# A change to a kernel

A Trainium2 kernel in Tile for eight cores. Each change is traced through the code before it is run; then its result is given, and at the end why.

## The inputs

From the reference program:

~~~python
kernel_name = 'mk_adj_resnorm_d4_adj_r2_6e0825'
~~~

The reference program's inputs, by name, type and shape, before any split over the cores:

~~~text
x: bfloat16 [8, 1024, 64]
adj: bfloat16 [1024, 1024]
L0_gnn_H: bfloat16 [1024, 64]
L0_gnn_W: bfloat16 [64, 64]
L0_gnn_W_ind: bfloat16 [64, 64]
L0_gnn_a_node: bfloat16 [64]
L0_gnn_a_gn: bfloat16 [64]
L0_gnn_a_ge: bfloat16 [64]
L0_gnn_fcW: bfloat16 [64, 128]
L0_gnn_fcb: bfloat16 [128]
L0_gnn_av: bfloat16 [128]
L1_gnn_Wh: bfloat16 [8, 64, 128]
L1_gnn_bh: bfloat16 [8, 128]
L1_gnn_W_out: bfloat16 [1024, 64]
L1_gnn_b_out: bfloat16 [64]
L2_gnn_intervention_value: bfloat16 [1, 64]
L2_gnn_W1: bfloat16 [64, 128]
L2_gnn_b1: bfloat16 [64]
L2_gnn_W2: bfloat16 [64, 64]
L2_gnn_b2: bfloat16 [64]
L3_gnn_W: bfloat16 [64, 64]
L3_gnn_a: bfloat16 [128]
~~~

## The kernel

This version passes the check below. Parts that the changes do not touch are left out, as marked.

~~~python
import numpy as np
import ml_dtypes
import concourse.bass as bass
import concourse.tile as tile
from concourse import mybir
F32 = mybir.dt.float32
BF = mybir.dt.bfloat16
ACT = mybir.ActivationFunctionType
ALU = mybir.AluOpType
AX = mybir.AxisListType
_N_CORES = 8
_GROUPS = [list(range(8))]
_SLOTS = 12
_NEG = -1.0e30
def input_shard_spec():
    return {"x": (("core_a", "core_b", "hbm"), None, None)}
def _windows():
    w = (1.0 + np.arange(1024)) ** -0.5
    w = w / w.mean()
    p = np.clip(0.00390625 * w[:, None] * w[None, :], 0.0, 1.0)
    np.fill_diagonal(p, 1.0)
    pg = np.stack([1.0 - np.prod(1.0 - p[g * 64:(g + 1) * 64], axis=0) for g in range(16)])
# ... lines 23 to 34 left out
    off = np.concatenate([[0], np.cumsum(nb)]) * 128
    return ([int(v) for v in nb], [int(v) for v in nbg], lo.tolist(), wid.tolist(),
            [int(v) for v in top], [int(v) for v in off[:-1]], int(off[-1]))
_NB, _NBG, _LO, _WID, _TOP, _OFF, _SLT = _windows()
_WMAX = max(128, max(max(w) for w in _WID[:4]))
_OKN = 651
_ALL = 127.5
def _constants():
    idx = np.arange(128)
    tri = np.tile(np.triu(np.ones((64, 64), np.float32)), (2, 1))
# ... lines 45 to 49 left out
    iota = np.tile(np.arange(256, dtype=np.float32), (128, 1))
# ... lines 51 to 55 left out
    for k, v in parts.items():
        offs[k] = (n, n + v.shape[1])
        cols.append(v)
        n += v.shape[1]
    return np.ascontiguousarray(np.concatenate(cols, 1)), offs
def kernel(tc, ins, outs):
    _emit(tc, ins, outs, None)
def _emit(tc, ins, outs, dbg):
    nc = tc.nc
    V, S, G, T = nc.vector, nc.scalar, nc.gpsimd, nc.tensor
    def mm(out, lhsT, rhs, start=True, stop=True):
        return T.matmul(out, lhsT, rhs, start=start, stop=stop, skip_group_check=True)
    from contextlib import ExitStack
    with ExitStack() as ctx:
        cp = ctx.enter_context(tc.sbuf_pool(name="consts", bufs=1))
        wp = ctx.enter_context(tc.sbuf_pool(name="work", bufs=1))
        rp = ctx.enter_context(tc.sbuf_pool(name="rot", bufs=2))
        pp = ctx.enter_context(tc.psum_pool(name="psum", bufs=1))
        def pa(name):
            return pp.tile([128, 1024], F32, name=name, tag="A", bufs=2)
        def pb(shape, name, dt=F32):
            return pp.tile(shape, dt, name=name, tag="B", bufs=3)
        def pc_(shape, name, dt=F32):
            return pp.tile(shape, dt, name=name, tag="C", bufs=1)
        home = {}
        def sb(shape, name, dt=BF, tag=None, pool=wp):
            tag = tag or name
            return home.setdefault(tag, pool).tile(shape, dt, name=name, tag=tag)
        def cb(shape, name, dt=BF, tag=None):
            return sb(shape, name, dt, tag, cp)
        S.preload_act_table_set("exp_and_others")
        cnp, coff = _constants()
        cst_d = nc.inline_tensor(cnp.astype(ml_dtypes.bfloat16), name="kconst")
        cst = cb([128, cnp.shape[1]], "cst")
        def cc(k, p0=0, p1=128):
            a, b = coff[k]
            return cst[p0:p1, a:b]
        def load(shape, name, src, eng=None, dt=BF):
            t_ = cb(shape, name, dt)
            (eng or nc.sync).dma_start(out=t_[:], in_=src)
            return t_
        col = lambda k: ins[k][:].rearrange("(p o) -> p o", o=1)
        row = lambda k: ins[k][:].rearrange("(o f) -> o f", o=1).to_broadcast([128, 64])
# ... lines 99 to 122 left out
        lod = nc.inline_tensor(np.tile(np.concatenate([np.array(_LO, np.float32).T.reshape(-1),
# ... lines 124 to 130 left out
        adjT = cb([128, 8, 1024], "adjT")
        QQ = cb([128, 8, 2, 8, 64], "QQ")
        for mt in range(8):
            nc.sync.dma_start_transpose(out=adjT[:, mt, :], in_=ins["adj"][:, mt * 128:(mt + 1) * 128])
        rep_d = nc.inline_tensor(np.tile(np.eye(64), (1, 8)).astype(ml_dtypes.bfloat16), name="krep")
        for hf in range(2):
            r = slice(64 - hf * 64, 128 - hf * 64)
            nc.sync.dma_start(out=QQ[r, :, hf, :, :].rearrange("p t h j -> p t (h j)"),
                              in_=rep_d[:, :][:, None, :].to_broadcast([64, 8, 512]))
        bo = load([128, 64], "bo", row("L1_gnn_b_out"), nc.gpsimd)
        iv = load([64, 1], "iv", ins["L2_gnn_intervention_value"][0, :].rearrange("(p o) -> p o", o=1), nc.gpsimd)
        W1 = load([64, 128], "W1", ins["L2_gnn_W1"][:, :], nc.gpsimd)
        W2 = cb([64, 2, 64], "W2")
        nc.gpsimd.dma_start(out=W2[:, 0, :], in_=ins["L2_gnn_W2"][:, :])
        b1 = cb([128, 1], "b1")
        nc.gpsimd.dma_start(out=b1[0:64, :], in_=col("L2_gnn_b1"))
        nc.gpsimd.dma_start(out=b1[64:128, :], in_=col("L2_gnn_b1"))
        b2 = load([64, 1], "b2", col("L2_gnn_b2"), nc.gpsimd)
        b2B = load([128, 64], "b2B", row("L2_gnn_b2"), nc.gpsimd)
        W3 = load([64, 64], "W3", ins["L3_gnn_W"][:, :], nc.gpsimd)
        a3 = load([64, 2], "a3", ins["L3_gnn_a"][:].rearrange("(o p) -> p o", p=64), nc.gpsimd)
        ones = cb([128, 128], "ones")
        G.memset(ones[:], 1.0)
        okt = cb([128, _OKN], "okt")
        okn = [0]
        def okay(src, op, val, eng=None):
            sh = list(src.shape)
            n = int(np.prod(sh[1:]))
            o = okt[0:sh[0], okn[0]:okn[0] + n]
            if len(sh) == 3:
                o = o.rearrange("p (a b) -> p a b", a=sh[1])
            elif len(sh) == 4:
                o = o.rearrange("p (a b c) -> p a b c", a=sh[1], b=sh[2])
            (eng or G).tensor_scalar(o, src, val, None, op)
            okn[0] += n
        navc = cb([128, 1], "navc")
        V.tensor_scalar(navc[:], fca[:, 1:2], -1.0, None, ALU.mult)
        fcbf = cb([128, 1], "fcbf", F32)
        V.tensor_copy(fcbf[:], fca[:, 0:1])
        pidx4 = cb([128, 1], "pidx4", F32)
        V.tensor_scalar(pidx4[:], cc("pidx"), 4.0, None, ALU.add)
        eps = cb([128, 1], "eps", F32)
        V.memset(eps[:], 1e-5)
        def layernorm(pre, outs_, parts=2, ordered=False):
            n = 8 // parts
            for i in range(parts):
                c = slice(i * n, i * n + n)
                st = rp.tile([128, n, 6], F32, name="ln_st", tag="ln_st")
                ag = rp.tile([128, n, 2], F32, name="ln_ag", tag="ln_ag")
                for t in range(n):
                    V.bn_stats(st[:, t, :], pre[:, i * n + t, :])
                for t in range(n):
                    V.bn_aggr(ag[:, t, :], st[:, t, :])
                lnv = rp.tile([128, n], F32, name="ln_ln", tag="ln_ln")
                with tc.issue_after(rstd_i.ins) if ordered and i else ExitStack():
                    S.activation(lnv[:], ag[:, :, 1], ACT.Ln, bias=eps[:])
                rstd = rp.tile([128, n], F32, name="ln_rstd", tag="ln_rstd")
                rstd_i = S.activation(rstd[:], lnv[:], ACT.Exp, scale=-0.5)
                cent = rp.tile([128, n, 64], F32, name="ln_cent", tag="ln_cent")
                V.tensor_tensor(cent[:], pre[:, c, :], ag[:, :, 0:1].to_broadcast([128, n, 64]), ALU.subtract)
                for eng, o in outs_:
                    eng.tensor_tensor(o[:, c, :], cent[:], rstd[:, :, None].to_broadcast([128, n, 64]), ALU.mult)
        ps = pb([64, 1024], "ps_xT", BF)
        for t in range(8):
            T.transpose(ps[:, t * 128:(t + 1) * 128], xn[:, t, :], I128)
        xT = cb([64, 1024], "xT")
        S.activation(xT[:], ps[:], ACT.Copy)
        maskN = cb([128, 8, 2, 64], "maskN")
        V.tensor_scalar(maskN[:, :, 0, :], Hn[:], 0.0, None, ALU.is_gt)
        V.tensor_copy(maskN[:, :, 1, :], maskN[:, :, 0, :])
        ps = pb([128, 512], "ps_mT", BF)
        for t in range(8):
            T.transpose(ps[(t // 4) * 64:(t // 4) * 64 + 64, (t % 4) * 128:(t % 4) * 128 + 128], maskN[:, t, 0, :], I128)
        maskP = cb([128, 512], "maskP")
        V.tensor_copy(maskP[:], ps[:])
        ps = pb([64, 64], "ps_wt", BF)
        T.transpose(ps[:], Wx[:, 0:64], I64)
        WT = cb([64, 64], "WT")
        V.tensor_copy(WT[:], ps[:])
        ps = pb([64, 2], "ps_wa")
        mm(ps[:], WT[:], avec[:])
        V.tensor_copy(Wx[:, 64:66], ps[:])
        bg = tc.high_priority(-4000)
        bg.__enter__()
        pct = pc_([128, 8, 16], "ps_cnt")
        for t in range(8):
            for mt in range(8):
                mm(pct[:, mt, t * 2:t * 2 + 2], adjN[:, t, mt * 128:(mt + 1) * 128], cc("half"))
        mem = sb([128, 8, 16], "mem")
        V.tensor_scalar(mem[:], pct[:], 1.0, None, ALU.min)
        prk_ = pc_([128, 8, 16], "ps_rank")
        for mt in range(8):
            mm(prk_[:, mt, :], cc("triu"), mem[:, mt, :], start=mt == 0, stop=False)
        for mt in range(7):
            mm(prk_[:, mt + 1:8, :], ones[:], mem[:, mt:mt + 1, :].to_broadcast([128, 7 - mt, 16]), start=False)
        key = sb([128, 8, 16], "rkey", F32)
        V.tensor_tensor(key[:], prk_[:], mem[:], ALU.mult)
        V.tensor_tensor(key[:], key[:], lot[:, 0:128].rearrange("p (a g) -> p a g", g=16), ALU.subtract)
        kl = sb([128, 8, 8, 2], "kl")
        V.tensor_copy(kl[:].rearrange("p t m g -> p m t g"), key[:].rearrange("p m (t g) -> p m t g", g=2))
        iotaW = cb([128, _WMAX, 16], "iotaW")
        G.tensor_copy(iotaW[:], cc("iota")[:, 1:_WMAX + 1][:, :, None].to_broadcast([128, _WMAX, 16]))
        LN = cb([128, 2, _SLT], "LN")
        negc = cb([128, 1], "negc", F32)
        V.memset(negc[:], _NEG)
        for t in range(8):
            for hf in range(2):
# ... lines 238 to 242 left out
        def selectors(t):
            W = max(_WID[t])
            if t < 4:
# ... lines 246 to 250 left out
                Sel[t] = [[sel[:, 0:_WID[t][mt], 2 * mt + hf] for hf in range(2)] for mt in range(8)]
                return
            sel = cb([128, sum(_WID[t]), 2], f"sel{t}")
            sl = []
            o = 0
            for mt in range(8):
                W = _WID[t][mt]
# ... lines 258 to 276 left out
        we = sb([128, 8], "we", F32)
        S.activation(we[:].rearrange("p (a t) -> p a t", a=2), sl0[:], ACT.Exp)
        hN = cb([128, 8, 65], "hN")
        S.activation(hN[:].rearrange("p (a t) f -> p a t f", a=2)[:, :, :, 0:64], phv[:, :, :, 0:64], ACT.Copy)
# ... lines 281 to 290 left out
        for hf in range(2):
            r = slice(hf * 64, hf * 64 + 64)
            mm(pcum[r, :], tri[r, :], maskP[r, :])
        rden = sb([128, 1], "rden", F32)
# ... lines 295 to 298 left out
        ex = sb([128, 64], "ex", F32)
        S.activation(ex[:], aggn[:, 1, :], ACT.Exp)
        yN = cb([128, 8, 65], "yN")
        S.activation(yN[:, :, 0:64], psy[:], ACT.Copy)
        G.memset(yN[:, :, 64:65], 1.0)
        keyP = cb([128, 512], "keyP")
        V.tensor_tensor(keyP[:], pcum[:], maskP[:], ALU.mult)
        V.tensor_scalar(ex[:], ex[:], 1.0, -1.0, ALU.min, ALU.add)
        heN = sb([128, 64], "heN")
        V.tensor_tensor(heN[:], ex[:], aggn[:, 1, :], ALU.max)
# ... lines 309 to 320 left out
        t1 = sb([128, 128], "t1")
        S.activation(t1[:], pst[:], ACT.Tanh, bias=fcbf[:])
        OHs = cb([128, 4, 512], "OHs")
        for k in range(3):
# ... lines 325 to 327 left out
        wb = gw[:, 1:2]
        S.activation(wb, pse[:], ACT.Exp)
        pcn = pa("ps_cumN")
        pcnv = pcn[:].rearrange("p (a c) -> p a c", a=2)[:, :, 0:256].rearrange("p a (t e) -> p a t e", t=4)
        for t in range(8):
            r = slice((t // 4) * 64, (t // 4) * 64 + 64)
            mm(pcnv[:, t // 4, t % 4, :], maskP[r, (t % 4) * 128:(t % 4) * 128 + 128], tri[r, :])
        keyN = cb([128, 8, 66], "keyN")
        V.tensor_tensor(keyN[:, :, 0:64].rearrange("p (a t) e -> p a t e", a=2), pcnv,
                        maskN[:, :, 0, :].rearrange("p (a t) e -> p a t e", a=2), ALU.mult)
        rem = sb([128, 8], "rem")
        V.tensor_scalar(rem[:].rearrange("p (a t) -> p a t", a=2), pcnv[:, :, :, 63], 3.0, 0.0, ALU.subtract, ALU.max)
        pbs = pb([128, 8], "ps_base")
        mm(pbs[:], cc("tris"), rem[:])
# ... lines 342 to 371 left out
        bg.__enter__()
        g1, g2 = tc.issue_after(dve_gate.ins), tc.issue_after(pe_gate.ins)
        g1.__enter__()
        g2.__enter__()
# ... lines 376 to 383 left out
        V.tensor_tensor(W0[:], WhT[:, :, None, :].to_broadcast([128, 8, 2, 64]),
                        WhT[:, :, 63:64, None].to_broadcast([128, 8, 2, 64]), ALU.subtract)
        Wb = sb([128, 8, 2, 64], "Wb", BF, "G2")
        V.tensor_copy(Wb[:], W0[:])
# ... lines 388 to 401 left out
        B2 = cb([128, 8, 64], "B2")
        S.activation(B2[:], ps[:], ACT.Copy, scale=0.01)
        def gather(out, t, lhs, bk, swap=False):
            started = set()
            for mt in range(8):
                W = _WID[t][mt]
                for hf in range(2):
                    lo = _LO[2 * t + hf][mt]
                    x0, x1_ = max(lo, bk * 512), min(lo + W, bk * 512 + 512)
                    if x0 < x1_:
                        o = (64 - hf * 64) if swap else hf * 64
                        mm(out[o:o + 64, x0 - bk * 512:x1_ - bk * 512], lhs(mt, hf),
                           Sel[t][mt][hf][:, x0 - lo:x1_ - lo], start=hf not in started, stop=False)
                        started.add(hf)
        def neg(t):
            for bk in range((_NB[t] + 3) // 4):
                pn = pc_([128, 512], "ps_N")
                gather(pn, t, lambda mt, hf: adjT[:, mt, t * 128 + hf * 64:t * 128 + hf * 64 + 64], bk, True)
                for hf in range(2):
                    r = slice(64 - hf * 64, 128 - hf * 64)
                    n = min(_TOP[2 * t + hf] - bk * 512, 512)
                    o = _OFF[t] + bk * 512
                    if n > 0:
                        S.activation(LN[r, hf, o:o + n], pn[r, 0:n], ACT.Identity, scale=-_NEG, bias=negc[r, :])
        for t in (0, 1, 4, 5):
            neg(t)
# ... lines 428 to 433 left out
        for hf in range(2):
            r = slice(hf * 64, hf * 64 + 64)
            mm(plv[:, hf, :, 0:3], I128, hN[:, hf * 4:hf * 4 + 4, 64:65].to_broadcast([128, 4, 3]), stop=False)
            for t in range(4):
                mm(plv[:, hf, t, 3:4], OHn[:, :, hf * 4 + t], hN[:, hf * 4 + t, 64:65], start=False, stop=False)
        for t in range(4):
            for k in range(4):
                for hf in range(2):
                    r = slice(hf * 64, hf * 64 + 64)
                    mm(pgw[:, hf, t, k, :], OHs[r, k, t * 128:(t + 1) * 128], gw[r, :], start=False)
        betaf = sb([128, 8, 4], "betaf", F32)
        beta = sb([128, 8, 4], "beta")
        S.activation(betaf[:].rearrange("p (a t) k -> p a t k", a=2), plv, ACT.Tanh, scale=0.5)
        V.tensor_scalar(beta[:], betaf[:], 0.5, 0.5, ALU.mult, ALU.add)
        U = cb([128, 8, 65, 4], "U")
# ... lines 449 to 452 left out
        for t2 in range(4):
            pD = pa("ps_D")
            pDv = pD[:].rearrange("p (a b k f) -> p a b k f", a=2, b=2, k=4)
            for a in range(2):
                t = t2 * 2 + a
                r = slice((t // 4) * 64, (t // 4) * 64 + 64)
                mm(pDv[:, a, 0, 0:3, :], I128, hN[:, t:t + 1, 0:64].to_broadcast([128, 3, 64]), stop=False)
                mm(pDv[:, a, 0, 3, :], OHn[:, :, t], hN[:, t, 0:64], start=False, stop=False)
                for k in range(4):
                    mm(pDv[:, a, :, k, :], OHs[r, k, (t % 4) * 128:(t % 4) * 128 + 128],
                       aggn[r, :, :].rearrange("p a f -> p (a f)"), start=False)
            tq = slice(t2 * 2, t2 * 2 + 2)
            DA = rp.tile([128, 2, 2, 64, 4], BF, name="DA", tag="P", bufs=3)
            after = tc.issue_after(E_i[t2 - 2].ins) if t2 >= 2 else ExitStack()
            with after:
                S.activation(DA[:].rearrange("p a b f k -> p (a b) k f"), pDv.rearrange("p a b k f -> p (a b) k f"),
                             ACT.Copy)
            z = rp.tile([128, 2, 64, 4], BF, name="z", tag="z")
            V.tensor_tensor(z[:], DA[:, :, 0], beta[:, tq, None, :].to_broadcast([128, 2, 64, 4]), ALU.mult)
            V.tensor_tensor(z[:], z[:], DA[:, :, 1], ALU.add)
            E = rp.tile([128, 2, 64, 4], BF, name="E", tag="E")
# ... lines 474 to 538 left out
            pre = sb([128, 8, 64], "pre", F32, "pre")
            pre_gate = V.tensor_tensor(pre[:], pm[:], q0[:], ALU.add)
            return pre, pre_gate, q0_i
        pre, pre_gate, q0_i = pair_attention(pair, True)
# ... lines 543 to 555 left out
        def turn(a):
            for t in range(a * 4, a * 4 + 4):
                for hf in range(2):
                    r = slice(hf * 64, hf * 64 + 64)
                    g = T.transpose(ps[r, t, :], xa[r, t, :], eye[r, hf * 64:hf * 64 + 64])
            V.tensor_copy(xaX[:, a * 4:a * 4 + 4, :], ps[:, a * 4:a * 4 + 4, :])
            return g
        def query(t):
# ... lines 564 to 568 left out
            prod = rp.tile([128, 8, 64], BF, name="prod", tag="prod")
# ... lines 570 to 578 left out
        def keys(t):
            keys_x(t)
            keys_v(t)
        def keys_x(t):
            for bk in range((_NB[t] + 3) // 4):
                px = pc_([128, 512], "ps_x")
                gather(px, t, lambda mt, hf: xa[:, mt, :], bk)
                for hf in range(2):
                    r = slice(hf * 64, hf * 64 + 64)
                    n = min(_TOP[2 * t + hf] - bk * 512, 512)
                    o = _OFF[t] + bk * 512
                    if n > 0:
                        V.tensor_copy(LN[r, hf, o:o + n], px[r, 0:n])
        def keys_v(t):
            lst = [(b, hf) for b in range(_NB[t]) for hf in range(2) if b < _NBG[2 * t + hf]]
            for c in range(0, len(lst), 8):
                part = lst[c:c + 8]
                pv = pb([128, 8, 64], "ps_V")
                for i, (b, hf) in enumerate(part):
                    mm(pv[:, i, :], LN[:, hf, _OFF[t] + b * 128:_OFF[t] + (b + 1) * 128], eye[:, hf * 64:hf * 64 + 64])
                o = (_OFF[t] // 128) * 2 + c
                g = V.tensor_copy(Vs[:].rearrange("p b a f -> p (b a) f")[:, o:o + len(part), :], pv[:, 0:len(part), :])
            return g
# ... lines 602 to 618 left out
        def scores(t, u):
            pS = pa("ps_S")
            for i, (hf, b) in enumerate(u):
                q = slice(_OFF[t] + b * 128, _OFF[t] + (b + 1) * 128)
                mm(pS[:, i * 512:(i + 1) * 512], LN[:, hf, q], QQ[:, t, hf, :, :].rearrange("p h j -> p (h j)"))
            P = rp.tile([128, 1024], BF, name="P", tag="P", bufs=3)
            n = len(u) * 512
            S.activation(P[:, 0:n], pS[:, 0:n], ACT.Exp)
            return P
        def values(t, u, last, P):
            first = t not in pU
            if first:
                pU[t] = pb([128, 4, 2, 64], "ps_U")
            for i, (hf, b) in enumerate(u):
                for hp in range(4):
                    mm(pU[t][:, hp, hf, :], P[:, i * 512 + hp * 128:i * 512 + hp * 128 + 128],
                       Vs[:, _OFF[t] // 128 + b, hf, :], start=first and i == 0 and hp == 0, stop=False)
        def hidden(t):
            pu = pU.pop(t)
            V.reciprocal(rhA[:, t], pu[:, :, :, 63])
            un = rp.tile([128, 4, 2, 64], BF, name="un", tag="z")
            V.tensor_tensor(un[:], pu[:], rhA[:, t, :, :, None].to_broadcast([128, 4, 2, 64]), ALU.mult)
            pt = pb([128, 512], "ps_uT", BF)
            for hp in range(4):
                T.transpose(pt[:, hp * 128:hp * 128 + 128], un[:, hp, :, :].rearrange("p a f -> p (a f)"), I128)
            ut = rp.tile([128, 8, 64], BF, name="ut", tag="E")
            V.tensor_copy(ut[:].rearrange("p h j -> p (h j)"), pt[:])
            return t, ut
        def hidden2(t, ut):
# ... lines 648 to 653 left out
            R = rp.tile([128, 8, 2, 64], BF, name="R", tag="R", bufs=2)
# ... lines 655 to 666 left out
        HK = cb([66, 1024], "HK", BF, "OHn")
        HQ = cb([66, 1024], "HQ", BF, "OHp")
        G.memset(V2[:, :, 64:65], 1.0)
        G.memset(HK[64:66, :], 1.0)
        def out_prologue(t0, t1):
# ... lines 672 to 677 left out
            hx = rp.tile([128, n, 66], BF, name="hx", tag="prod")
# ... lines 679 to 687 left out
        def out_scores(nh, m2):
            pS = pa("ps_S2")
            cols = slice(nh * 512, nh * 512 + 512)
            for i in range(2):
                mt = 2 * m2 + i
                mm(pS[:, i * 512:i * 512 + 512], HK[:, mt * 128:(mt + 1) * 128], HQ[:, cols], stop=False)
                mm(pS[:, i * 512:i * 512 + 512], I128, negT[:, mt, cols], start=False)
            P = rp.tile([128, 2, 512], BF, name="P", tag="P", bufs=3)
            S.activation(P[:].rearrange("p a b -> p (a b)"), pS[:], ACT.Exp)
            return nh, m2, P
        pO = {}
        def out_values(nh, m2, P):
            if nh not in pO:
                pO[nh] = pb([128, 4, 65], "ps_O")
            for i in range(2):
                mt = 2 * m2 + i
                for t in range(4):
                    mm(pO[nh][:, t, :], P[:, i, t * 128:(t + 1) * 128], V2[:, mt, :],
                       start=m2 == 0 and i == 0 and t == 0, stop=mt == 7)
        def keep_warm(n):
            pw = pc_([128, 512], "ps_warm")
            for _ in range(n):
                mm(pw[:], I128, adjT[:, 0, 0:512])
# ... lines 711 to 713 left out
        def out_finish(a):
            c = slice(a * 4, a * 4 + 4)
            V.reciprocal(ro[:, c], pO[a][:, :, 64])
            V.tensor_tensor(oo[:, c, :], pO[a][:, :, 0:64], ro[:, c, None].to_broadcast([128, 4, 64]), ALU.mult)
            V.scalar_tensor_tensor(oo[:, c, :], oo[:, c, :], 0.01, oo[:, c, :], ALU.mult, ALU.max)
            V.tensor_tensor(pre1[:, c, :], oo[:, c, :], x1[:, c, :], ALU.add)
# ... lines 720 to 723 left out
        def finish_hidden():
            hidden2(*hid)
            for at, a, b in ((4, 0, 4), (6, 4, 7), (7, 7, 8)):
                if hid[0] == at:
                    out_prologue(a, b)
        for i, (t, u, last) in enumerate(units):
            P = scores(t, u)
# ... lines 731 to 765 left out
        with tc.issue_after(xa_gate.ins), tc.issue_after(xx_gate.ins):
# ... lines 767 to 803 left out
            V.tensor_copy(wa3[:], ps[:, 0:128])
        with tc.high_priority(-200), tc.issue_after(xa_gate.ins):
            kw = sb([128, 8, 16], "kw", F32, "pd_")
            G.tensor_tensor(kw[:], key[:], lot[:, 128:256].rearrange("p (a g) -> p a g", g=16), ALU.subtract)
            okay(kw[:], ALU.is_le, 0.0)
            km = sb([128, 8, 16], "km", F32, "ps_")
            G.tensor_tensor(km[:], key[:], mem[:], ALU.mult)
            G.tensor_tensor(km[:], km[:], mem[:], ALU.subtract)
            okay(km[:], ALU.is_ge, 0.0)
            okay(we[:], ALU.is_lt, 1e25)
# ... lines 814 to 830 left out
        def fill(n):
            for _ in range(n):
                mm(pbin[:, 192:508], I128, adjT[:, 0, 0:316], start=False, stop=False)
        def binary(i0, i1):
            for i in range(i0, i1):
                dd = Db[i // 8][:, (i % 8) * 128:(i % 8 + 1) * 128]
                mm(pbin[:, 0:128], dd, dd, start=i == 0, stop=i == 63)
        binary(0, 24)
        for t in range(8):
            for h2 in range(4):
                for hf in range(2):
                    o = 128 + t * 8 + h2 * 2 + hf
                    mm(pbin[:, o:o + 1], QQ[:, t, hf, 2 * h2:2 * h2 + 2, :].rearrange("p h j -> p (h j)"),
                       eye[:, hf * 64 + 63:hf * 64 + 64], start=False, stop=False)
        pre = pre1
        x2 = cb([128, 8, 64], "x2", F32)
        xb2 = cb([128, 8, 64], "xb2")
        layernorm(pre[:], [(V, xb2[:]), (G, x2[:])])
        if dbg is not None and "x2" in dbg:
            nc.sync.dma_start(out=dbg["x2"][:, :].rearrange("(t p) f -> p t f", p=128), in_=x2[:])
        x2c_i, v_i = [None], [None]
        def layer2(x2, xb2):
# ... lines 853 to 857 left out
            for step in range(3):
                ph = [pb([128, 256], "ps_h2") for _ in range(2)]
                u = rp.tile([128, 2, 2, 2, 64], BF, name="u", tag="z")
                def gathered(tiles, c, first=False, last=False):
                    for i, mt in enumerate(tiles):
                        for hf in range(2):
                            st = first if isinstance(first, bool) else first[hf]
                            mm(ph[c][hf * 64:hf * 64 + 64, :], u[:, (mt % 4) // 2, mt // 4, mt % 2, :],
                               adjT[:, mt, hf * 512 + c * 256:hf * 512 + c * 256 + 256],
                               start=st and i == 0, stop=last and i == len(tiles) - 1)
                def rectified(c):
                    hT[c] = rp.tile([128, 256], BF, name="hT", tag="E")
                    S.activation(hT[c][:], ph[c][:], ACT.Relu, bias=(b1f if step == 0 else b1e)[:])
                if step == 0:
                    pua = pa("ps_u")
                    pu = [pua[:, k * 512:k * 512 + 256].rearrange("p (t f) -> p t f", t=4) for k in range(2)]
                    for a in range(2):
                        cols = slice(a * 512, a * 512 + 512)
                        own = slice(a * 64, a * 64 + 64)
                        for t in range(a * 4, a * 4 + 4):
                            for k in range(1 + a):
                                T.transpose(ps[k * 64:k * 64 + 64, t * 128:(t + 1) * 128], xb2[:, t, :], I128)
                        fill((3, 3)[a])
                        rows = slice(0, 64 + 64 * a)
                        V.tensor_copy(vT[rows, cols], ps[rows, cols])
                        if a == 0:
# ... lines 884 to 892 left out
                        for c in range(2):
                            gathered(range(a * 4, a * 4 + 4), c, (False, a == 0), a == 1)
                            if a == 1:
                                rectified(c)
                else:
                    hs = list(hT)
                    for q in range(2):
                        pua = pa("ps_u")
                        for t in range(2):
                            for k in range(2):
                                r = slice(k * 64, k * 64 + 64)
                                mm(pua[:, k * 512 + t * 64:k * 512 + t * 64 + 64], hs[q][r, t * 128:t * 128 + 128],
                                   L2M[r, 1, :])
                        V.tensor_tensor(u[:, q], pua[:].rearrange("p (k c) -> p k c", k=2)[:, :, 0:128].rearrange(
                            "p k (t f) -> p k t f", t=2), uc[:, None, None, :].to_broadcast([128, 2, 2, 64]), ALU.add)
                        for k in range(2):
                            r = slice(k * 64, k * 64 + 64)
                            mm(ph[q][r, :], L2M[r, 0, :], hs[q][r, :], start=q == 0, stop=False)
                        for c in range(2):
                            gathered([q * 2, q * 2 + 4, q * 2 + 1, q * 2 + 5], c, q == 0 and c == 1, q == 1)
                            if q == 1:
                                rectified(c)
            pvs = [pb([128, 4, 64], "ps_v") for _ in range(2)]
            for q in range(2):
                for t in range(2):
                    for k in range(2):
                        r = slice(k * 64, k * 64 + 64)
                        v_i[0] = mm(pvs[k][:, q * 2 + t, :], hT[q][r, t * 128:t * 128 + 128], L2T[r, 2, :])
            pre = sb([128, 8, 64], "pre2", F32, "pre")
            for a in range(2):
                V.tensor_tensor(pre[:, a * 4:a * 4 + 4, :], pvs[a][:], x2c[:, a * 4:a * 4 + 4, :], ALU.add)
            return pre
        pre = layer2(x2, xb2)
        adjP = negT
        with tc.high_priority(-200), tc.issue_after(x2c_i[0].ins):
            for mt in (1, 3, 0, 2, 4, 5, 6, 7):
                G.tensor_copy(adjP[:, mt, :].rearrange("m (t p) -> m t p", t=8),
                              adjT[:, mt, :].rearrange("m (p t) -> m t p", t=8))
        with tc.issue_after(v_i[0].ins):
            binary(24, 64)
        bin_ = sb([128, 128], "bin_", F32, "pd_")
        with tc.high_priority(-100):
            V.tensor_tensor(bin_[:], pbin[:, 0:128], I128, ALU.mult)
            okay(bin_[:], ALU.is_le, 0.0)
        xb3 = cb([128, 8, 64], "xb3", BF, "maskP")
        layernorm(pre[:], [(V, xb3[:])])
        if dbg is not None and "x3" in dbg:
            d3 = sb([128, 8, 64], "d3", F32, "fc")
            V.tensor_copy(d3[:], xb3[:])
# ... lines 942 to 950 left out
        for a in range(2):
            c = slice(a * 512, a * 512 + 512)
            for t in range(a * 4, a * 4 + 4):
                T.transpose(ps[:, t * 128:(t + 1) * 128], xb3[:, t, :], I128)
# ... lines 955 to 959 left out
            if a == 0:
                S.activation(R3v[:, 0:64, :], pe1v[:, 0:64, :], ACT.Exp, scale=0.8)
            fill((0, 0)[a])
        E2 = sb([128, 8], "E2", F32)
        S.activation(E2[:].rearrange("p (a t) -> p a t", a=2), pwv[:, :, :, 64], ACT.Exp)
        S.activation(R3v[:, 64:128, :], pe1v[:, 64:128, :], ACT.Exp, scale=0.8)
        F2 = sb([128, 8], "F2", F32)
        S.activation(F2[:].rearrange("p (a t) -> p a t", a=2), pwv[:, :, :, 64], ACT.Exp, scale=0.2)
        nF2 = sb([128, 8], "nF2", F32)
        V.tensor_scalar(nF2[:], F2[:], -1.0, None, ALU.mult)
        e12 = sb([128, 2, 4, 2], "e12", F32)
        S.activation(e12[:], pwv[:, :, :, 64:66], ACT.Square)
        okay(e12[:], ALU.is_lt, 900.0)
        with tc.high_priority(-400):
            okay(rhA[:].rearrange("p t a b -> p t (a b)"), ALU.is_lt, 1e31)
            okay(rhA[:].rearrange("p t a b -> p t (a b)"), ALU.is_gt, 1e-30)
# ... lines 976 to 984 left out
        FW = sb([128, 8, 65], "FW", BF, "keyN")
# ... lines 986 to 990 left out
        x3r = sb([128, 8, 64], "x3r", F32, "fd")
        with tc.high_priority(-60):
            S.activation(x3r[:], px[:], ACT.Copy)
        pO = [pb([128, 4, 65], "ps_O3") for _ in range(2)]
# ... lines 995 to 997 left out
        for mt in (1, 3, 5, 7):
            Ps[mt] = sb([128, 1024], f"P3_{mt}", BF, {1: "pairT", 3: "R2", 5: "G1", 7: "G2"}[mt])
            S.activation(Ps[mt][:], R3[:], ACT.Relu, scale=E2[:, mt:mt + 1], bias=nF2[:, mt:mt + 1])
            if split[mt] is G:
                G.tensor_tensor(Ps[mt][:], Ps[mt][:], adjP[:, mt, :], ALU.mult)
        opened = []
        def linear(tiles):
            for m in tiles:
                for t in range(8):
                    mm(pO[t // 4][:, t % 4, :], adjP[:, m, t * 128:(t + 1) * 128], FW[:, m, :],
                       start=not opened and t % 4 == 0, stop=False)
                opened.append(m)
        linear([1, 3])
        for i, mt in enumerate(order):
            if mt not in split:
                Ps[mt] = rp.tile([128, 1024], BF, name="P3", tag="R" if mt == 6 else "P", bufs=2 if mt == 6 else 3)
                V.tensor_scalar(Ps[mt][:], R3[:], E2[:, mt:mt + 1], F2[:, mt:mt + 1], ALU.mult, ALU.max)
            if split.get(mt) is not G:
                V.tensor_tensor(Ps[mt][:], Ps[mt][:], adjP[:, mt, :], ALU.mult)
            P3v = Ps[mt][:].rearrange("m (t p) -> m t p", t=8)
            for t in range(8):
                mm(pO[t // 4][:, t % 4, :], P3v[:, t, :], Wh3[:, mt, :], start=False, stop=i == 7)
            linear(([5], [7], [], [], [], [], [], [])[i])
        assert okn[0] == _OKN, okn
        spare = sb([128, 1], "spare")
        S.activation(spare[:], pbin[:, 192:193], ACT.Copy)
        oks = sb([128, 1], "oks", F32)
        S.activation(okt[:], okt[:], ACT.Copy, accum_out=oks[:])
        okl = sb([128, 9], "okl")
        G.tensor_scalar(okl[:, 8:9], oks[:], _OKN - 0.5, None, ALU.is_gt)
        r3 = sb([128, 8], "r3", F32)
        o3 = sb([128, 8, 64], "o3", F32, "fa")
        for a in range(2):
            V.reciprocal(r3[:, a * 4:a * 4 + 4], pO[a][:, :, 64])
        V.tensor_scalar(okl[:, 0:8], r3[:], 1e20, None, ALU.is_lt)
        if dbg is not None and "ok" in dbg:
            nc.sync.dma_start(out=dbg["ok"][:, :], in_=okt[:])
        okm = sb([128, 1], "okm")
        V.tensor_reduce(okm[:], okl[:], axis=AX.X, op=ALU.min)
        pok = pbin[:, 511:512]
        mm(pok, ones[:], okm[:])
        bad = sb([128, 1], "bad", mybir.dt.int32)
        V.tensor_scalar(bad[:], pok, _ALL, None, ALU.is_lt)
        pre3 = sb([128, 8, 64], "pre3", F32, "Vs")
        e3 = sb([128, 8, 64], "e3", F32, "fb")
        q3 = sb([128, 8, 64], "q3", F32, "fc")
        for a in range(2):
            c = slice(a * 4, a * 4 + 4)
            V.tensor_tensor(o3[:, c, :], pO[a][:, :, 0:64], r3[:, c, None].to_broadcast([128, 4, 64]), ALU.mult)
            S.activation(e3[:, c, :], o3[:, c, :], ACT.Exp)
            V.scalar_tensor_tensor(q3[:, c, :], o3[:, c, :], 0.0, x3r[:, c, :], ALU.max, ALU.add)
            V.scalar_tensor_tensor(pre3[:, c, :], e3[:, c, :], 1.0, q3[:, c, :], ALU.min, ALU.add)
        def slow():
            def gat_rows(KT, hN_, D, nt, An):
                pS = pa("ps_gs")
                for c in range(2):
                    mm(pS[:, c * 512:c * 512 + 512], KT[:, nt * 128:nt * 128 + 128], KT[:, c * 512:c * 512 + 512])
                sc = sb([128, 1024], "gs_s", F32, "sel0")
                V.tensor_tensor(sc[:], pS[:], An[:, nt, :], ALU.mult)
                zz = sb([128, 1024], "gs_z", BF, "sel2")
                V.tensor_scalar(zz[:], sc[:], 0.0, -1e16, ALU.is_equal, ALU.mult)
                V.tensor_tensor(sc[:], sc[:], zz[:], ALU.add)
                return attend(sc, [hN_[:, mt, 0:D] for mt in range(8)], D)
            def attend(sc, vals, D):
                mx = sb([128, 1], "gs_m", F32)
                V.reduce_max(mx[:], sc[:], axis=AX.X)
                V.tensor_scalar(mx[:], mx[:], -1.0, None, ALU.mult)
                den = sb([128, 1], "gs_d", F32)
                Pf = rp.tile([128, 1024], BF, name="Pf", tag="P", bufs=3)
                S.activation(Pf[:], sc[:], ACT.Exp, bias=mx[:], accum_out=den[:])
                pt = pb([128, 1024], "ps_gT", BF)
                for mt in range(8):
                    T.transpose(pt[:, mt * 128:mt * 128 + 128], Pf[:, mt * 128:mt * 128 + 128], I128)
                PT = rp.tile([128, 1024], BF, name="PT", tag="P", bufs=3)
                V.tensor_copy(PT[:], pt[:])
                pn = pb([128, 128], "ps_gn")
                for mt in range(8):
                    mm(pn[:, 0:D], PT[:, mt * 128:mt * 128 + 128], vals[mt], start=mt == 0, stop=mt == 7)
                rd = sb([128, 1], "gs_r", F32)
                V.reciprocal(rd[:], den[:])
                return pn, rd
            def turned(tiles, name, tag, n=64):
                pt = pb([n, 1024], "ps_tu", BF)
                for t in range(8):
                    T.transpose(pt[:, t * 128:t * 128 + 128], tiles[t], I128)
                o = cb([n, 1024], name, BF, tag)
                V.tensor_copy(o[:], pt[:])
                return o
            def elu(dst, src, tmp):
                V.tensor_scalar(tmp, src, 0.0, None, ALU.min)
                S.activation(tmp, tmp, ACT.Exp)
                V.tensor_scalar(dst, src, 0.0, None, ALU.max)
                V.scalar_tensor_tensor(dst, tmp, -1.0, dst, ALU.add, ALU.add)
            def masked(dst, sc, mk, neg_, tmp):
                V.tensor_scalar(tmp, mk, 1.0, neg_, ALU.subtract, ALU.mult)
                V.tensor_tensor(dst, sc, mk, ALU.mult)
                V.tensor_tensor(dst, dst, tmp, ALU.add)
            def rows_of(view):
                An = cb([128, 8, 1024], "An", BF, "adjN")
                for t in range(8):
                    pt = pb([128, 1024], "ps_An", BF)
                    for mt in range(8):
                        T.transpose(pt[:, mt * 128:mt * 128 + 128], view(t, mt), I128)
                    V.tensor_copy(An[:, t, :], pt[:])
                return An
            An = rows_of(lambda t, mt: adjT[:, mt, t * 128:t * 128 + 128])
            xTs = turned([xn[:, t, :] for t in range(8)], "xTs", "xT")
# ... lines 1105 to 1120 left out
            den = sb([128, 1], "gs_d", F32)
            S.activation(tm[:], sl[:], ACT.Exp, bias=mx[0:64], accum_out=den[0:64])
            rd = sb([128, 1], "gs_r", F32)
            V.reciprocal(rd[0:64], den[0:64])
# ... lines 1125 to 1129 left out
            alT = rp.tile([128, 8, 64], BF, name="s_alT", tag="z")
# ... lines 1131 to 1142 left out
            for t in range(8):
                mm(pg_[:], alT[:, t, :], hs[:, t, 0:64], start=t == 0, stop=t == 7)
            ag = sb([64, 64], "s_ag")
            V.tensor_copy(ag[:], pg_[:])
            agf = sb([64, 64], "s_agf", F32, "gej")
            V.tensor_copy(agf[:], pg_[:])
# ... lines 1149 to 1152 left out
            V.tensor_copy(heb[:, 0, :], hef[:])
            V.tensor_copy(heb[:, 1, :], ag[:])
            pt = pb([64, 3, 128], "ps_sT", BF)
            T.transpose(pt[:, 0, 0:64], heb[:, 0, :], I64)
# ... lines 1157 to 1163 left out
            ts = sb([128, 64], "s_ts", BF, "heT")
            S.activation(ts[:], pp_[:, 0, :], ACT.Tanh, bias=fcbf[:])
            avB = sb([128, 128], "s_avB", BF, "t1")
            V.tensor_copy(avB[:], fca[:, 1:2].to_broadcast([128, 128]))
# ... lines 1168 to 1172 left out
            for e0 in range(0, 64, 16):
                pS = pa("ps_sB")
                for e in range(16):
                    ec = sb([64, 128], "s_ec", BF, "heb")
                    V.tensor_copy(ec[:], eye[0:64, e0 + e:e0 + e + 1].to_broadcast([64, 128]))
                    mm(pS[:, e * 64:e * 64 + 64], ec[:], ag[:])
                V.tensor_copy(agB[:, e0:e0 + 16, :].rearrange("p e f -> p (e f)"), pS[:])
            gs = sb([128, 8, 64], "s_g", F32, "fa")
            for t in range(8):
# ... lines 1182 to 1187 left out
                den = sb([128, 1], "gs_d", F32)
                S.activation(lc[:], lc[:], ACT.Exp, bias=mx[:], accum_out=den[:])
                rd = sb([128, 1], "gs_r", F32)
                V.reciprocal(rd[:], den[:])
                V.tensor_scalar(lc[:], lc[:], rd[:], None, ALU.mult)
                S.activation(lt[:], sg[:, 1, :], ACT.Tanh, scale=0.5, bias=hg[:, t:t + 1])
                V.tensor_scalar(lt[:], lt[:], 0.5, 0.5, ALU.mult, ALU.add)
                for c in range(4):
                    es = slice(c * 16, c * 16 + 16)
                    dm = sb([128, 2, 16, 64], "s_d", F32, "LN")
                    d, m = dm[:, 0], dm[:, 1]
                    V.tensor_tensor(d, hs[:, t:t + 1, 0:64].to_broadcast([128, 16, 64]), agB[:, es, :], ALU.subtract)
                    V.tensor_tensor(d, d, lt[:, es, None].to_broadcast([128, 16, 64]), ALU.mult)
                    V.tensor_tensor(d, d, agB[:, es, :], ALU.add)
# ... lines 1202 to 1205 left out
                    if c == 0:
                        V.tensor_copy(gs[:, t, :], gp[:])
                    else:
                        V.tensor_tensor(gs[:, t, :], gs[:, t, :], gp[:], ALU.add)
            ys = cb([128, 8, 65], "s_y", BF, "U")
# ... lines 1211 to 1215 left out
            prs = rp.tile([128, 8, 2, 64], BF, name="s_pair", tag="E")
# ... lines 1217 to 1227 left out
            xas = cb([128, 8, 64], "s_xa", BF, "xa")
            layernorm(pre_s[:], [(V, xas[:]), (G, x1s[:])])
            xT1 = turned([xas[:, t, :] for t in range(8)], "s_xT1", "xT")
            hacc = sb([128, 8, 64], "s_hacc", F32, "fa")
            V.memset(hacc[:], 0.0)
            with tc.For_i(0, 8, 1) as h:
                whs = sb([64, 128], "s_wh", BF, "t1")
                V.tensor_copy(whs[:], Wh[:, bass.ds(h, 1), :].rearrange("p o d -> p (o d)"))
# ... lines 1236 to 1268 left out
            hTo = turned([hbs[:, t, :] for t in range(8)], "s_hTo", "xT")
            pre_s = sb([128, 8, 64], "s_pre1", F32, "pre")
            for nt in range(8):
                pn, rd = gat_rows(hTo, hbs, 64, nt, An)
# ... lines 1273 to 1277 left out
            xb2s = cb([128, 8, 64], "s_xb2", BF, "xb2")
            layernorm(pre_s[:], [(V, xb2s[:]), (G, x2s[:])])
            pre_s = layer2(x2s, xb2s)
            xb3s = cb([128, 8, 64], "s_xb3", BF, "maskP")
            layernorm(pre_s[:], [(V, xb3s[:])])
            xT3 = turned([xb3s[:, t, :] for t in range(8)], "s_xT3", "xT")
            An3 = rows_of(lambda t, mt: adjT[:, mt, :].rearrange("m (p t) -> m t p", t=8)[:, t, :])
            wa2 = sb([64, 128], "s_wa2", BF, "t1")
            V.tensor_copy(wa2[:], W3T[:, 64:65].to_broadcast([64, 128]))
            w3s = rp.tile([128, 8, 64], BF, name="s_w3", tag="z")
            pw_ = pb([128, 8, 64], "ps_s4")
            for t in range(8):
                mm(pw_[:, t, :], xT3[:, t * 128:t * 128 + 128], W3T[:, 0:64])
            V.tensor_copy(w3s[:], pw_[:])
            x3v_ = xT3[:].rearrange("f (p t) -> f t p", t=8)
            pe_ = pb([128, 8], "ps_s5")
            px_ = pb([128, 8, 64], "ps_s6", BF)
            for t in range(8):
                mm(pe_[:, t:t + 1], x3v_[:, t, :], W3T[:, 65:66])
                T.transpose(px_[:, t, :], x3v_[:, t, :], I64)
            e1s = sb([128, 8], "s_e1", F32)
            V.tensor_copy(e1s[:], pe_[:])
            x3s = sb([128, 8, 64], "s_x3", F32, "fd")
            V.tensor_copy(x3s[:], px_[:])
            oS = sb([128, 8, 64], "s_o3", F32, "fa")
            for t in range(8):
                pS = pa("ps_s7")
                for c in range(2):
                    mm(pS[:, c * 512:c * 512 + 512], wa2[:], xT3[:, c * 512:c * 512 + 512])
                sc = sb([128, 1024], "s_sc3", F32, "sel0")
                V.tensor_scalar(sc[:], pS[:], e1s[:, t:t + 1], None, ALU.add)
                V.scalar_tensor_tensor(sc[:], sc[:], 0.2, sc[:], ALU.mult, ALU.max)
                m3 = sb([128, 1024], "s_m3", BF, "sel2")
                V.tensor_scalar(m3[:], An3[:, t, :], 0.0, None, ALU.is_gt)
                tm3 = sb([128, 1024], "s_tm3", F32, "LN")
                masked(sc[:], sc[:], m3[:], 9e15, tm3[:])
                pn, rd = attend(sc, [w3s[:, mt, :] for mt in range(8)], 64)
                V.tensor_scalar(oS[:, t, :], pn[:, 0:64], rd[:], None, ALU.mult)
            es_ = sb([128, 8, 64], "s_es", F32, "fb")
            elu(oS[:], oS[:], es_[:])
            V.tensor_tensor(pre3[:], oS[:], x3s[:], ALU.add)
        redo = nc.values_load(bad[0:1, 0:1], min_val=0, max_val=1)
        xo = cb([128, 512], "xo")
        with tc.If(redo > 0, preferred_fallthrough_block=False) as arm:
            slow()
            layernorm(pre3[:], [(V, xo[:].rearrange("p (t f) -> p t f", t=8))], ordered=True)
        with arm.Else():
            layernorm(pre3[:], [(V, xo[:].rearrange("p (t f) -> p t f", t=8))], ordered=True)
        if dbg is not None:
            nc.sync.dma_start(out=dbg["o"][:, :].rearrange("(p t) f -> p (t f)", p=128), in_=xo[:])
            return
        ov = outs[0][:, :, :].rearrange("r (p t) f -> p r (t f)", p=128)
        ev = [QQ[:, 2 * i:2 * i + 2].rearrange("p t a h j -> p (t a h j)").rearrange("p (r f) -> p r f", r=8)
              for i in range(2)]
        with tc.collective(replica_groups=_GROUPS, shared_outs=ev, sems=2) as cl:
            for i in range(2):
                cl.remote_dma_broadcast_einops(ev[i], xo[:, i * 256:i * 256 + 256], remote_sem=cl.sems[i],
                                               repeat="R p f -> S p R f")
            for i in range(2):
                cl.wait_inc(cl.sems[i], 16, acquire=[ev[i]])
        for i in range(2):
            nc.sync.dma_start(out=ov[:, :, i * 256:i * 256 + 256], in_=ev[i])
~~~

## The check

Each version is built for the chip and then run in the instruction-level simulator with its race detector on. The run must end, and the outputs must be finite and agree with the reference within bounds. A version can fail by a data race, a semaphore race, a deadlock, NaN or inf, wrong values, a read of memory that it has not written, or a refusal by the build. The simulator fills memory that was never written with NaN and refuses most reads of bytes that still belong to an earlier tile. Tile gives a tile its slot at its first write; tiles of one tag take their slots in the order in which the code first writes them, while other ready work may be reordered; a deadlock over slots is found when the kernel is built.

## Change 1, to the kernel above

~~~diff
--- before.py
+++ after.py
@@ -173,23 +173,29 @@
         V.memset(eps[:], 1e-5)
         def layernorm(pre, outs_, parts=2, ordered=False):
             n = 8 // parts
+            last = None
             for i in range(parts):
-                c = slice(i * n, i * n + n)
-                st = rp.tile([128, n, 6], F32, name="ln_st", tag="ln_st")
-                ag = rp.tile([128, n, 2], F32, name="ln_ag", tag="ln_ag")
-                for t in range(n):
-                    V.bn_stats(st[:, t, :], pre[:, i * n + t, :])
-                for t in range(n):
-                    V.bn_aggr(ag[:, t, :], st[:, t, :])
-                lnv = rp.tile([128, n], F32, name="ln_ln", tag="ln_ln")
-                with tc.issue_after(rstd_i.ins) if ordered and i else ExitStack():
-                    S.activation(lnv[:], ag[:, :, 1], ACT.Ln, bias=eps[:])
-                rstd = rp.tile([128, n], F32, name="ln_rstd", tag="ln_rstd")
-                rstd_i = S.activation(rstd[:], lnv[:], ACT.Exp, scale=-0.5)
-                cent = rp.tile([128, n, 64], F32, name="ln_cent", tag="ln_cent")
-                V.tensor_tensor(cent[:], pre[:, c, :], ag[:, :, 0:1].to_broadcast([128, n, 64]), ALU.subtract)
-                for eng, o in outs_:
-                    eng.tensor_tensor(o[:, c, :], cent[:], rstd[:, :, None].to_broadcast([128, n, 64]), ALU.mult)
+                cent, rstd, last = centred(pre, i * n, n, last if ordered else None)
+                scaled(cent, rstd, i * n, n, outs_)
+        def centred(pre, t0, n, after=None):
+            c = slice(t0, t0 + n)
+            st = rp.tile([128, n, 6], F32, name="ln_st", tag="ln_st")
+            ag = rp.tile([128, n, 2], F32, name="ln_ag", tag="ln_ag")
+            for t in range(n):
+                V.bn_stats(st[:, t, :], pre[:, t0 + t, :])
+            for t in range(n):
+                V.bn_aggr(ag[:, t, :], st[:, t, :])
+            lnv = rp.tile([128, n], F32, name="ln_ln", tag="ln_ln")
+            with tc.issue_after(after.ins) if after is not None else ExitStack():
+                S.activation(lnv[:], ag[:, :, 1], ACT.Ln, bias=eps[:])
+            rstd = rp.tile([128, n], F32, name="ln_rstd", tag="ln_rstd")
+            last = S.activation(rstd[:], lnv[:], ACT.Exp, scale=-0.5)
+            cent = rp.tile([128, n, 64], F32, name="ln_cent", tag="ln_cent")
+            V.tensor_tensor(cent[:], pre[:, c, :], ag[:, :, 0:1].to_broadcast([128, n, 64]), ALU.subtract)
+            return cent, rstd, last
+        def scaled(cent, rstd, t0, n, outs_):
+            for eng, o in outs_:
+                eng.tensor_tensor(o[:, t0:t0 + n, :], cent[:], rstd[:, :, None].to_broadcast([128, n, 64]), ALU.mult)
         ps = pb([64, 1024], "ps_xT", BF)
         for t in range(8):
             T.transpose(ps[:, t * 128:(t + 1) * 128], xn[:, t, :], I128)
@@ -1046,7 +1052,9 @@
             V.tensor_tensor(o3[:, c, :], pO[a][:, :, 0:64], r3[:, c, None].to_broadcast([128, 4, 64]), ALU.mult)
             S.activation(e3[:, c, :], o3[:, c, :], ACT.Exp)
             V.scalar_tensor_tensor(q3[:, c, :], o3[:, c, :], 0.0, x3r[:, c, :], ALU.max, ALU.add)
-            V.scalar_tensor_tensor(pre3[:, c, :], e3[:, c, :], 1.0, q3[:, c, :], ALU.min, ALU.add)
+            if a == 0:
+                V.scalar_tensor_tensor(pre3[:, c, :], e3[:, c, :], 1.0, q3[:, c, :], ALU.min, ALU.add)
+                ready = centred(pre3[:], 0, 4)
         def slow():
             def gat_rows(KT, hN_, D, nt, An):
                 pS = pa("ps_gs")
@@ -1322,7 +1330,11 @@
             slow()
             layernorm(pre3[:], [(V, xo[:].rearrange("p (t f) -> p t f", t=8))], ordered=True)
         with arm.Else():
-            layernorm(pre3[:], [(V, xo[:].rearrange("p (t f) -> p t f", t=8))], ordered=True)
+            xv = [(V, xo[:].rearrange("p (t f) -> p t f", t=8))]
+            scaled(ready[0], ready[1], 0, 4, xv)
+            V.scalar_tensor_tensor(pre3[:, 4:8, :], e3[:, 4:8, :], 1.0, q3[:, 4:8, :], ALU.min, ALU.add)
+            rest = centred(pre3[:], 4, 4)
+            scaled(rest[0], rest[1], 4, 4, xv)
         if dbg is not None:
             nc.sync.dma_start(out=dbg["o"][:, :].rearrange("(p t) f -> p (t f)", p=128), in_=xo[:])
             return
~~~

### Trace

**Step 1. The hunks in order.**
- Hunk 1 splits `layernorm` into `centred` (tiles `ln_st`, `ln_ag`, `ln_ln`, `ln_rstd`, `ln_cent` of pool `rp`, bufs=2) and `scaled` (the final multiply). `rstd_i` becomes `last`, passed as `after`.
- Hunk 2, in the `for a in range(2)` tail, writes `pre3[:, 0:4, :]` only for a == 0 and calls `ready = centred(pre3[:], 0, 4)`. It drops the write of `pre3[:, 4:8, :]` there. Buffers: `pre3` (tag "Vs"), `e3` (tag "fb"), `q3` (tag "fc"), and the `ln_*` tags.
- Hunk 3 changes the `Else` arm: `scaled` on `ready`, then the upper half of `pre3` from `e3` and `q3`, then `centred(pre3[:], 4, 4)` and `scaled`. The `If` arm's text stays. No semaphore, PSUM tile or collective is touched.

**Step 2. Does the split keep the arithmetic of `layernorm`?**
With parts=2, n=4. Trip i=0 gives t0=0, with bn_stats on `pre[:, 0..3, :]`, c = 0:4, and output `o[:, 0:4, :]`. Trip i=1 gives t0=4, rows 4 to 7, c = 4:8. These are the old slices. For `ordered=False`, `after` is None on both trips. For `ordered=True`, trip 0 passes None and trip 1 passes the Exp of trip 0, which is what `ordered and i` selected. `rstd` and `cent` are written inside `centred` before it returns them. `last` is bound locally in each function. The operands remain SBUF tiles with the former shapes, so the refactor is equivalent.

**Step 3. Is `ready` computed from written data?**
For a=0, c = 0:4: `o3`, `e3` and `q3` are written on rows 0:4, then `pre3[:, 0:4, :]`, then `centred` reads `pre3[:, 0..3, :]`. The operand `pre3[:]` is sliced before use, so rows 4:8 are not read. For a=1, `e3[:, 4:8]` and `q3[:, 4:8]` are written, and `pre3[:, 4:8]` is left empty.
- `Else` arm: the scalar_tensor_tensor fills `pre3[:, 4:8, :]` before `centred(pre3[:], 4, 4)` reads it.
- `If` arm: `V.tensor_tensor(pre3[:], oS[:], x3s[:], ALU.add)` at the end of `slow()` fills all eight rows before `layernorm(pre3[:], ...)`.

Every row has a writer on each path.

**Step 4. Do both arms write all of `xo`?**
In the `Else` arm, `scaled(..., 0, 4, xv)` writes t 0:4 and `scaled(..., 4, 4, xv)` writes t 4:8. The view is 8 × 64 = 512 columns, so nothing is missing.

**Step 5. Can the `ln_cent` and `ln_rstd` slots serve the `If` arm while `ready` is alive?**
`ready`'s `cent` and `rstd` are last read by `scaled(ready[0], ready[1], 0, 4, xv)` in `Else`, which the code writes after the whole `If` arm. Until then each of those two tags has one of its two slots occupied. In `slow()`, the first part of a `layernorm` takes the other slot. The second part then needs a slot while `ready` still holds one. Slots come from a free pool, so the first part's slot can serve again once its `scaled` multiply has read it, and that multiply precedes the second `centred` in the code. One free slot therefore suffices under free-pool allocation. `ln_st`, `ln_ag` and `ln_ln` finish inside `centred` and are not held. No failure is established here.

**Step 6. Which other tiles now live longer?**
Formerly the last reads of `e3` and `q3` were in the tail loop, before `slow()`:
`V.scalar_tensor_tensor(pre3[:, c, :], e3[:, c, :], 1.0, q3[:, c, :], ALU.min, ALU.add)`.
Now the last read is in the `Else` arm, on `e3[:, 4:8, :]` and `q3[:, 4:8, :]`. Both tiles must keep their slots across the `If` arm.

`q3` has tag "fc". The only other printed user is `d3 = sb([128, 8, 64], "d3", F32, "fc")`, under `dbg`, which is None here, and earlier in the code. No printed line in `slow()` asks for "fc"; some of `slow()`'s lines are left out.

`e3` is `sb([128, 8, 64], "e3", F32, "fb")`. Does anything inside `slow()` take "fb"? Near its end stands:
`es_ = sb([128, 8, 64], "s_es", F32, "fb")`
`elu(oS[:], oS[:], es_[:])`.
So a second tile of tag "fb" is first written inside the `If` arm, by `V.tensor_scalar(tmp, src, 0.0, None, ALU.min)` in `elu`.

**Step 7. How many slots does "fb" have?**
`sb` defaults to `pool=wp`, and `home.setdefault(tag, pool)` fixes the pool at the first use of the tag. `wp` is `tc.sbuf_pool(name="work", bufs=1)`. The `cb` alternative goes to `cp`, which also has bufs=1. `sb` passes no bufs of its own, so whichever pool is home, "fb" has exactly one slot.

**Step 8. Following the order of first writes and releases.**
- `e3` is written by the two Exp activations of the tail and owns the single slot.
- `s_es` needs that slot at its first write, inside the `If` arm. It can have it only after `e3`'s release, which depends on all of `e3`'s accessors.
- One accessor is now `V.scalar_tensor_tensor(pre3[:, 4:8, :], e3[:, 4:8, :], ...)`, inside `with arm.Else()`.
- An `If` block is scheduled as one unit and the `Else` follows it directly. The read in `Else` cannot be moved into or ahead of the `If` arm, so the arm cannot be finished before the slot is freed, and the slot cannot be freed before the arm is finished.

Could the run-time exclusivity of the arms help? Both arms are traced and scheduled whatever the value of `redo`. No printed line releases `e3` early on the `If` path. The cycle is therefore present when the kernel is built, even for inputs where `bad` is 0.

**Step 9. Was this cycle absent before?**
The old `Else` read only `pre3`, and `slow()` reads and writes that same tile without asking a new one of its tag in printed lines. The old `e3` was finished before the branch, so `s_es` got "fb" at once. Related reuses in `slow()`, such as `s_o3` on "fa" and `s_x3` on "fd", compete with `o3` and `x3r`. Their last printed readers are the `q3` and `e3` lines of the tail loop, which the diff leaves before the branch. These two stay clear.

**Step 10. Remaining places.**
The Ln of `ready` may fall between Exps on ScalarE. The Trainium skill's ScalarE activation page says the back end places a table load before each activation that needs one, so a switch costs time rather than values. The added vector work reads and writes SBUF with unchanged shapes. No PSUM read is moved.

**Step 11. Forecast.**
The finding is the one-slot tag "fb": `e3` is held until the `Else` arm while `s_es` in the `If` arm waits for it. It holds on every schedule and is met at build, before any value is computed. The held `ln_cent` and `ln_rstd` slots are a lesser risk and would point to the same class of failure. The forecast is a deadlock over slots found by the build.

Verdict before the run: it deadlocks (chance of passing: 5 in 100).

### Result

The version deadlocked.

~~~text
concourse.bass_interp.DeadlockException: Deadlock detected!
Tile q0_4209 (needed by I-4210, InstTensorScalarPtr from kernel.py::542) is waiting for a slot of tag 'fb' of pool 'work' (bufs=1); all of that tag's slots are held by e3_3095.
Tile s_hacc_4264 (needed by I-4265, InstMemset from kernel.py::1240) is waiting for a slot of tag 'fa' of pool 'work' (bufs=1); all of that tag's slots are held by pm_4211.
If the tiles on a line above must be live at the same time, raise bufs= for their tag or give some of them another tag.
Core 0, ins I-4214, InstTensorTensor from kernel.py::546 deadlocked waiting for instruction I-4210, InstTensorScalarPtr from kernel.py::542 to complete in instruction I-4214
Core 0, ins I-4219, InstBNStats from kernel.py::185 deadlocked waiting for instruction I-4214, InstTensorTensor from kernel.py::546 to complete in instruction I-4219
Core 0, ins I-4220, InstBNStats from kernel.py::185 deadlocked waiting for instruction I-4214, InstTensorTensor from kernel.py::546 to complete in instruction I-4220
Core 0, ins I-4223, InstBNStatsAggregate from kernel.py::187 deadlocked waiting for instruction I-4219, InstBNStats from kernel.py::185 to complete in instruction I-4223
Core 0, ins I-4224, InstBNStatsAggregate from kernel.py::187 deadlocked waiting for instruction I-4220, InstBNStats from kernel.py::185 to complete in instruction I-4224
Core 0, ins I-4228, InstActivation from kernels/tile_ow
~~~

## Trying a fix

Step 8 found the cycle on "fb": e3_3095 holds the slot, but the first waiter is q0_4209 (I-4210, line 542). I-4214 adds pm and q0, so pm_4211 keeps "fa" from s_hacc_4264. The repair must finish e3 before the branch; the last line is cut off.

~~~diff
--- before.py
+++ after.py
@@ -1053,6 +1053,6 @@
             S.activation(e3[:, c, :], o3[:, c, :], ACT.Exp)
             V.scalar_tensor_tensor(q3[:, c, :], o3[:, c, :], 0.0, x3r[:, c, :], ALU.max, ALU.add)
+            V.scalar_tensor_tensor(pre3[:, c, :], e3[:, c, :], 1.0, q3[:, c, :], ALU.min, ALU.add)
             if a == 0:
-                V.scalar_tensor_tensor(pre3[:, c, :], e3[:, c, :], 1.0, q3[:, c, :], ALU.min, ALU.add)
                 ready = centred(pre3[:], 0, 4)
         def slow():
@@ -1333,5 +1333,4 @@
             xv = [(V, xo[:].rearrange("p (t f) -> p t f", t=8))]
             scaled(ready[0], ready[1], 0, 4, xv)
-            V.scalar_tensor_tensor(pre3[:, 4:8, :], e3[:, 4:8, :], 1.0, q3[:, 4:8, :], ALU.min, ALU.add)
             rest = centred(pre3[:], 4, 4)
             scaled(rest[0], rest[1], 4, 4, xv)
~~~

Both halves of `pre3` are now written before the branch, so `e3` and `q3` have no reader in `Else` and "fb" and "fc" are free for `slow()`. The early `centred` stays, and no memory is added. The remaining risk is that `ready` holds one of two `ln_cent` and `ln_rstd` slots through the `If` arm; the other slot serves each part of `layernorm` in turn, so a pass is likely. Chance of passing: 85 in 100.

The patched version passed the check.

The run confirms that with the upper half of `pre3` written before the branch the build completes and the check passes; it was not run on a chip. The patch cures the fault and gives up only the deferred add of the upper half; `centred` before the branch stays. "The repair must finish e3 before the branch" is too strong: a tag of its own for `e3` would also break this cycle, if the space allows.

## Why change 1 failed

The deciding rule is that a tile written before the branch whose last accessor stands in the `Else` arm keeps its slot through the `If` arm, since both arms are scheduled whatever `redo` is. The last accessor of `e3` stood in `Else`, which cannot be ordered ahead of the `If` arm. With `bufs=1` in `work`, the message shows `e3` holding the only slot of "fb" while `q0`, in that arm, waits for it. In the passing kernel the last reader of `e3` stood in the tail loop, before the branch, so the `If` arm found the slot free.

On a chip. The build stops while the instructions are being ordered, so no program exists and nothing reaches a chip.

The trace in hindsight. The forecast was right and its cause is the real one. Steps 6 to 8 decided it.

Step 9 is false where it says "so `s_es` got "fb" at once": `q0` takes that tag earlier in the arm. Its "`slow()` reads and writes that same tile" is not borne out by the printed lines of `slow()`, which only write `pre3`; the `layernorm` after the call reads it.

Step 11 has `s_es` wait, but the message names `q0`. The tag of `q0` stands in a left-out line, so `s_es` was the printed witness.

Step 5's doubt is settled: the patched version still holds the `ln_cent` and `ln_rstd` slots of `ready` across the `If` arm, and it passes. Step 9's clearance of "fa" from `o3` agrees with the message, where `pm` holds it.

To carry over. When a change moves a tile's last access, read or write, into an `Else` arm, look up that tile's tag and slot count, and check whether the `If` arm, with the functions that it calls, needs more slots of that tag than the held tile leaves.
